# A change to a kernel

A Trainium2 kernel in raw Bass. Each change is traced through the code before it is run; then its result is given, and at the end why.

## The inputs

From the reference program:

~~~python
kernel_name = 'mk_gnn_preln_d1_gnn_r32_bc9a25'
~~~

The reference program's inputs, by name, type and shape:

~~~text
x: float32 [3125, 64]
src: int32 [53125]
dst: int32 [53125]
edge_attr_64: float32 [53125, 64]
L0_gnn_u: float32 [1, 16]
L0_gnn_W1a: float32 [128, 128]
L0_gnn_b1a: float32 [128]
L0_gnn_W1b: float32 [64, 128]
L0_gnn_b1b: float32 [64]
L0_gnn_W2a: float32 [128, 128]
L0_gnn_b2a: float32 [128]
L0_gnn_W2b: float32 [64, 128]
L0_gnn_b2b: float32 [64]
L0_gnn_Wr: float32 [64, 128]
L0_gnn_br: float32 [64]
~~~

## The kernel

This version passes the check below. Parts that the changes do not touch are left out, as marked.

~~~python
import math
# ... lines 2 to 8 stand in the diff
    HID = 128
    EP = edges_T.shape[1]
    GE, BE, K = 1024, 512, 8
    NG, NBK, NP = EP // GE, EP // BE, EP // GE // 2
# ... lines 13 to 19 stand in the diff
    PAIRS = [8, 8, 5, 3, 2]
    NPH = len(PAIRS)
    STARTS = [sum(PAIRS[:ph]) for ph in range(NPH + 1)]
    assert STARTS[-1] == NP
    def expected(ph):
# ... lines 25 to 40 stand in the diff
        m = min(3, TPR // C[ph])
        for b0 in range(0, NB, m):
            rounds.append((ph, b0, min(m, NB - b0)))
    first_round = [min(r for r, v in enumerate(rounds) if v[0] == ph) for ph in range(NPH)] + [len(rounds)]
    NT0 = first_round[NPH - 1]
    RR = 4
    TILES_A_GROUP = 20
    after = [[] for _ in range(NG)]
# ... lines 49 to 58 left out
    with ExitStack() as ctx:
        def sb(name, shape, dt=f32):
            return ctx.enter_context(nc.sbuf_tensor(name, shape, dt))
        def sem(name):
            return ctx.enter_context(nc.semaphore(name))
        ident = sb("ident", [128, 128])
# ... lines 65 to 67 left out
        place = sb("place", [128, 1])
        rec_mark = sb("rec_mark", [128, 1])
        marks = sb("marks", [128, BN])
# ... lines 71 to 77 stand in the diff
        wc = sb("wc", [HID, HID])
        w2r = sb("w2r", [HID, D])
        z_bias = sb("z_bias", [HID, 1])
        v_row = sb("v_row", [1, HID])
        bias_row = sb("bias_row", [1, D])
        w1b, w2a_r, w2a_h, w2b = (wl[0:D, k * 128:(k + 1) * 128] for k in range(4))
        wrz, wrh = wl[0:D, 512:512 + D], wl[0:D, 576:576 + D]
        b2a, b1b, b2b = wl[:, 640:641], wl[0:D, 641:642], wl[0:D, 642:643]
        br = wl[0:1, 648:648 + D]
        xs = sb("xs", [BN, NB, D])
        xc = sb("xc", [BN, NB, D])
        h = sb("h", [BN, NB, D])
        stat = sb("stat", [BN, 4, NB])
        hT = sb("hT", [D + 1, N])
# ... lines 92 to 104 stand in the diff
        srcq = sb("srcq", [128, NG, K])
        srci = sb("srci", [128, NG, K])
        mark = sb("mark", [128, NG, K])
        limit = sb("limit", [128, NG, K])
# ... lines 109 to 112 left out
        pos = sb("pos", [128, 3, PK])
        pos_i = sb("pos_i", [128, PB, K], i32)
# ... lines 115 to 121 stand in the diff
        sums = sb("sums", [BN, NB, RW])
        tot = sb("tot", [BN, 2, 3, RW])
        cnt = sb("cnt", [BN, 2, 3, 4])
        sbar = sb("sbar", [BN, 2, 3, HID])
# ... lines 126 to 129 left out
        slots_dram = nc.dram_tensor("slots_dram", (SLOTS, RW), f32, kind="Internal").ap()
        proj_dram = nc.dram_tensor("proj_dram", (N, HID), f32, kind="Internal").ap()
# ... lines 132 to 134 left out
        pg = flat_rows[:, 3400:3400 + HID]
        s_ea = flat_rows[:, 3600:3600 + HID]
        s_miss = flat_rows[0:1, 3800:3800 + 3 * BN]
        s_onehot = pay[:].rearrange("p u k w -> p (u k w)")[:, 0:NB * BN].rearrange("p (b i) -> p b i", b=NB)
        dst_at = sb("dst_at", [128, 1], i32)
        dst_all = sb("dst_all", [128, NG * K], i32)
        bank = ctx.enter_context(nc.psum_tensor("bank", [128, 8, 512], f32))
        RANK = bank[:, 6, 0:NQ]
# ... lines 143 to 150 stand in the diff
            bc="windows_checked", bt="check_transposed", ct="counts_transposed", bd="least_count",
            oh2="sum_onehot_made", ag="round_summed", tk="round_taken",
            xh="h_part_made", xhe="h_part_added", zh="z_h_made", zhe="z_h_evacuated",
            sb="mean_made", sT="mean_transposed", sTe="mean_T_evacuated", z="z_made", za="z_added", zr="z_relu",
            o="out_made", oe="out_added", out="out_stored", flag="flag_set")
        S = {k: sem(v) for k, v in names.items()}
# ... lines 157 to 171 stand in the diff
        def region(ph, b, m):
            first = BEGIN[ph] + b * C[ph] * 128
            return slots_dram[first:first + m * C[ph] * 128, :].rearrange("(v p t) w -> p v t w", p=128, t=C[ph])
# ... lines 175 to 177 left out
        def scatters_of(u, g):
            return 16 * K * len(range(u, g, PB))
        def loads_of_ring(r):
            return 16 * (r // RR + 1)
# ... lines 182 to 196 stand in the diff
                if g >= EB:
                    sp.wait_ge(S["H"], g - EB + 1)
# ... lines 199 to 236 stand in the diff
                if r == first_round[ph]:
                    for u in range(PB):
                        sp.wait_ge(s_sc[u], scatters_of(u, 2 * STARTS[ph + 1]))
# ... lines 240 to 251 stand in the diff
                    load_round(r)
                    loaded = r + 1
# ... lines 254 to 257 left out
            for upto in OUT_AT:
                hi = tails[upto - 1][1] + tails[upto - 1][2]
                sp.wait_ge(S["oe"], upto)
                sp.dma_start(o_v[:, lo:hi, :], ot[:, lo:hi, :]).then_inc(S["out"], 16)
                lo = hi
            sp.wait_ge(S["out"], 16 * len(OUT_AT))
            sp.wait_ge(S["flag"], 1)
            is_bad = sp.value_load(flag[0:1, 0:1], min_val=0, max_val=1)
            with sp.If(is_bad > 0):
                for half in range(2):
                    with sp.Fori(0, NG * K) as t:
                        sp.wait_ge(L["use"], t + (half * NG * K + 1))
                        sp.dma_start(s_ea[WS:128, :], edges_T[:, bass.ds(t * 128, 128)]).then_inc(L["ea"], 16)
                sp.wait_ge(L["oe"], NB)
                sp.dma_start(o_v, ot[:]).then_inc(L["out"], 16)
                sp.wait_ge(L["out"], 16)
        @block.gpsimd
        def _(pool):
            G = nc.gpsimd
            def count(t, pattern, first, down):
# ... lines 278 to 288 stand in the diff
            G.memset(restart[:, :, 0:1], 0.0).then_inc(S["const"], 1)
            G.memset(below[:], 1.0)
            G.memset(not_below[:], 1.0)
            G.memset(ones_row[:], 1.0)
            for ph in range(NPH):
                count(base[:, ph, 0:NB], [[C[ph] * 128, NB]], BEGIN[ph] - 1, 0)
            G.memset(base[:, :, NB:NQ], BIG).then_inc(S["id"], 1)
            pool.wait_ge(S["id"], 4)
            G.affine_select(out=below[:], in_=below[:], compare_op=ALU.is_gt, fill=0.0, base=0,
# ... lines 298 to 304 stand in the diff
                u = g % PB
                if g % 2 == 0 and g // 2 in STARTS:
                    pool.wait_ge(s_fill[STARTS.index(g // 2)], 16)
# ... lines 308 to 313 left out
            pool.wait_ge(S["flag"], 1)
            is_bad = pool.value_load(flag[0:1, 0:1], min_val=0, max_val=1)
# ... lines 316 to 321 stand in the diff
                        pool.sem_inc(L["gate"], 1)
                        pool.indirect_dma_start(out=pg, out_offset=None, in_=proj_dram,
                                                in_offset=bass.IndirectOffsetOnAxis(ap=dst_at[:, 0:1], axis=0)).then_inc(L["pg"], 16)
        @block.vector
        def _(dve):
            V = nc.vector
            done = [0]
            def link(ins):
                done[0] += 1
                ins.then_inc(S["v"], 1)
                dve.wait_ge(S["v"], done[0])
            parts = ((0, EARLY_CHUNKS), (EARLY_CHUNKS, NB))
            def center(part):
                b0, b1 = parts[part]
# ... lines 336 to 338 left out
                V.tensor_tensor(xc[:, b0:b1, :], xs[:, b0:b1, :], stat[:, 0, b0:b1].unsqueeze(2).to_broadcast((BN, b1 - b0, D)),
                                ALU.subtract).then_inc(S["xc"], 1)
            def variance(part):
                b0, b1 = parts[part]
                dve.wait_ge(S["sq"], part + 1)
                link(V.tensor_reduce(stat[:, 1, b0:b1], ot[:, b0:b1, :], axis=AX.X, op=ALU.add))
                V.tensor_scalar(stat[:, 1, b0:b1], stat[:, 1, b0:b1], 1.0 / D, EPS, ALU.mult, ALU.add).then_inc(S["var"], 1)
            def make_h(part):
                b0, b1 = parts[part]
                dve.wait_ge(S["sd"], part + 1)
                link(V.reciprocal(stat[:, 3, b0:b1], stat[:, 2, b0:b1]))
# ... lines 350 to 363 stand in the diff
            link(V.tensor_scalar(srci[:], srci[:], MAGIC, -MAGIC, ALU.add, ALU.add))
            link(V.tensor_scalar(srci[:], srci[:], float(BN - 1), None, ALU.min))
            link(V.scalar_tensor_tensor(srcq[:], srci[:], -float(NB), src_in[:], ALU.mult, ALU.add))
# ... lines 367 to 381 left out
            def ranks_b(i):
                dve.wait_ge(S["rk"], i + 1)
                V.tensor_tensor(slot_t[:], incl[:], by_bucket(RANK), ALU.add).then_inc(S["rs"], 1)
# ... lines 385 to 389 left out
                for g in (2 * i, 2 * i + 1):
# ... lines 391 to 394 left out
                    V.tensor_copy(pos_i[:, u, :], pos[:, 2, (g % 2) * K:(g % 2 + 1) * K]).then_inc(S["pos"], 1)
            def onehot(g):
# ... lines 397 to 405 stand in the diff
                n = m * C[ph]
                dve.wait_ge(s_rows[r % RR], loads_of_ring(r))
                if r >= 2:
                    dve.wait_ge(S["ag"], r - 1)
                V.tensor_tensor(oh2[:, r % 2, 0:n, :], marks[:].unsqueeze(1).to_broadcast((128, n, BN)),
                                round_tiles(r)[:, :, MARK].unsqueeze(2).to_broadcast((128, n, BN)), ALU.is_equal).then_inc(S["oh2"], 1)
# ... lines 412 to 414 left out
            def take(r):
                ph, b0, m = rounds[r]
                dve.wait_ge(S["ag"], r + 1)
                if ph == 0:
                    V.tensor_copy(sums[:, b0:b0 + m, :], summed(r)).then_inc(S["tk"], 1)
                else:
                    dve.wait_ge(S["tk"], first_round[ph])
                    V.tensor_tensor(sums[:, b0:b0 + m, :], sums[:, b0:b0 + m, :], summed(r), ALU.add).then_inc(S["tk"], 1)
            def check_ranks(ph):
                dve.wait_ge(S["rkd"], STARTS[ph + 1])
                link(V.tensor_tensor(region_fill[:], RANK[0:1, :], base[:, ph, :], ALU.subtract))
# ... lines 426 to 454 stand in the diff
                if i and i in STARTS:
                    check_ranks(STARTS.index(i) - 1)
# ... lines 457 to 462 left out
                if i == 0:
                    center(1)
                    variance(1)
# ... lines 466 to 477 stand in the diff
                        if r >= 1:
                            take(r - 1)
            check_ranks(NPH - 1)
# ... lines 481 to 488 left out
            V.tensor_reduce(stat[:, 0, 0:1], sums[:, :, MARK], axis=AX.X, op=ALU.min).then_inc(S["bc"], 1)
# ... lines 490 to 528 left out
                    V.tensor_copy(flag[:], bad[:, 15:16]).then_inc(S["bd"], 1)
# ... lines 530 to 538 left out
            with dve.If(is_bad > 0):
# ... lines 540 to 545 left out
                dve.sem_inc(L["use"], 1)
                for half in range(2):
                    with dve.Fori(0, NG * K) as t:
                        dve.wait_ge(L["use"], t + (half * NG * K + 1))
                        V.tensor_copy(dst_at[:], dst_all[:, bass.ds(t, 1)]).then_inc(L["stage"], 1)
# ... lines 551 to 553 left out
                    for b in range(NB):
                        last = V.tensor_copy(sums[:, b, half * 64:half * 64 + 65], slow_acc(b))
# ... lines 556 to 577 left out
        def _(act):
            A = nc.scalar
            act.wait_ge(S["ones"], 1)
            A.activation(warm[:], place[0:1, :], ACT.Sqrt)
            parts = ((0, EARLY_CHUNKS), (EARLY_CHUNKS, NB))
            def squares(part):
                b0, b1 = parts[part]
                act.wait_ge(S["xc"], part + 1)
                A.activation(ot[:, b0:b1, :], xc[:, b0:b1, :], ACT.Square).then_inc(S["sq"], 1)
                act.wait_ge(S["sq"], part + 1)
                A.activation(xc[:, b0:b1, :], xc[:, b0:b1, :], ACT.Relu).then_inc(S["rx"], 1)
            def deviation(part):
                b0, b1 = parts[part]
                act.wait_ge(S["var"], part + 1)
                A.activation(stat[:, 2, b0:b1], stat[:, 1, b0:b1], ACT.Sqrt).then_inc(S["sd"], 1)
# ... lines 593 to 605 stand in the diff
                if g >= PB:
                    act.wait_ge(s_sc[u], scatters_of(u, g))
                b = 2 * (g % 2)
                A.activation(pay[:, u, :, 0:HID], bank[:, b:b + 2, :].rearrange("p b (k h) -> p (b k) h", h=HID), ACT.Relu).then_inc(S["rl"], 1)
# ... lines 610 to 641 stand in the diff
                    act.wait_ge(S["sT"], q + 1)
                    if q >= 2:
                        act.wait_ge(S["z"], q - 1)
                    A.copy(sbarT[:, q % 2, 0:m * BN], bank[:, 7, 0:m * BN]).then_inc(S["sTe"], 1)
                if q >= 2:
# ... lines 647 to 650 left out
                    A.activation(z1T[:, q % 2, 0:m * BN], zt[:, q % 2, 0:m * BN], ACT.Relu).then_inc(S["zr"], 1)
            act.wait_ge(S["flag"], 1)
# ... lines 653 to 658 stand in the diff
                        A.activation(s_row[:, 0:HID], bank[:, 0, 0:HID], ACT.Relu).then_inc(L["r"], 1)
                for b in range(NB):
                    act.wait_ge(L["za"], b + 1)
                    A.activation(z1T[:, 0, 0:BN], zt[:, 0, 0:BN], ACT.Relu).then_inc(L["zr"], 1)
        @block.tensor
        def _(pe):
            T = nc.tensor
            I = ident
            pe.wait_ge(S["id"], 2)
            def transpose_h(a, b0, n):
                if a >= 3:
                    pe.wait_ge(S["hTe"], a - 2)
# ... lines 671 to 689 stand in the diff
                T.matmul(RANK, ones_row[:], base[:, ph, :], start=True, stop=True, skip_group_check=True)
            def ranks_before(i):
                pe.wait_ge(S["rc"], i + 1)
                T.matmul(RANK, below[:], rowcnt[:], start=False, stop=True, skip_group_check=True).then_inc(S["rk"], 1)
            def ranks_on(i):
                pe.wait_ge(S["rs"], i + 1)
# ... lines 696 to 718 stand in the diff
                    for t in range(C[ph]):
                        n = v * C[ph] + t
                        last = T.matmul(bank[0:BN, 4 + r % 2, v * RW:(v + 1) * RW], oh2[:, r % 2, n, :], rows[:, r % RR, n, :],
                                        start=(t == 0), stop=(t == C[ph] - 1), skip_group_check=True)
# ... lines 723 to 744 stand in the diff
            for i in range(NP):
                if i and i in STARTS:
# ... lines 747 to 790 stand in the diff
                    last = T.transpose(bank[:, 7, v * BN:(v + 1) * BN], sbar[:, q % 2, v, :], I[0:BN, 0:BN])
                last.then_inc(S["sT"], 1)
            def z1(q):
                r, b0, m = tails[q]
                pe.wait_ge(S["sTe"], q + 1)
                if q == 0:
                    pe.wait_ge(S["rl"], NG)
                if q >= 2:
                    pe.wait_ge(S["za"], q - 1)
                T.matmul(bank[:, 2 + q % 2, 0:m * BN], wc[:], sbarT[:, q % 2, 0:m * BN], start=True, stop=True).then_inc(S["z"], 1)
            def outs(q):
# ... lines 802 to 805 left out
                for v in range(m):
                    last = T.matmul(bank[0:BN, q % 2, v * D:(v + 1) * D], z1T[:, q % 2, v * BN:(v + 1) * BN], w2r[:], start=True, stop=True,
                                    skip_group_check=True)
                last.then_inc(S["o"], 1)
            for q in range(NJ + 3):
                if q < NJ:
                    sum_round(NT0 + q)
                if q == 0:
                    pe.wait_ge(S["bc"], 2)
                    pe.wait_ge(S["rkf"], NPH)
                    T.transpose(bank[0:1, 6, 256:256 + BN], stat[:, 0, 0:1], I[0:BN, 0:BN]).then_inc(S["ct"], 1)
# ... lines 817 to 820 left out
                if 3 <= q:
                    outs(q - 3)
# ... lines 823 to 833 stand in the diff
                        for b in range(NB):
                            last = T.matmul(slow_acc(b), s_onehot[:, b, :], s_row[:, half * 64:half * 64 + 65], start=(first and b % 7 == 0),
                                            stop=False, skip_group_check=True)
                        last.then_inc(L["use"], 1)
                    if half:
                        pe.wait_ge(L["sums"], 1)
# ... lines 840 to 842 left out
                for b in range(NB):
                    pe.wait_ge(L["mean"], b + 1)
                    T.transpose(bank[:, 0, 0:BN], sbar[:, 0, 0, :], I[0:BN, 0:BN])
                    T.transpose(bank[0:1, 1, 0:BN], cnt[:, 0, 0, 3:4], I[0:BN, 0:BN]).then_inc(L["meanT"], 1)
# ... lines 847 to 851 left out
def kernel(**inputs):
# ... lines 853 to 856 left out
    x, src, dst, edges = (np.asarray(inputs[k]) for k in ("x", "src", "dst", "edge_attr_64"))
    w = {k[7:]: np.asarray(v) for k, v in inputs.items() if k.startswith("L0_gnn_")}
    N, D = x.shape
    E = src.shape[0]
    EP = -(-E // 2048) * 2048
# ... lines 862 to 865 left out
    edges_T = np.zeros((D, EP), np.float32)
    edges_T[:, :E] = edges.T
    blocks = dstp.reshape(-1, 512)
    w_early = np.concatenate([w["W1a"].T[:D], w["b1a"][None], w["W1a"].T[D:]])
    w_late = np.zeros((128, 712), np.float32)
# ... lines 871 to 876 left out
    w_late[:, 640] = w["b2a"]
    w_late[:D, 641] = w["b1b"]
    w_late[:D, 642] = w["b2b"]
# ... lines 880 to 886 stand in the diff
        a = np.ascontiguousarray(a)
        arrays[f"in_{name}"] = a
        args.append(nc.dram_tensor(f"in_{name}", a.shape, mybir.dt.from_np(a.dtype), kind="ExternalInput").ap())
# ... lines 890 to 893 left out
~~~

## The check

Each version is built for the chip and then run in the instruction-level simulator with its race detector on. The run must end, and the outputs must be finite and agree with the reference within bounds. A version can fail by a data race, a semaphore race, a deadlock, NaN or inf, wrong values, a read of memory that it has not written, or a refusal by the build. The simulator fills memory that was never written with NaN and refuses most reads of bytes that still belong to an earlier tile.

## Change 1, to the kernel above

~~~diff
--- before.py
+++ after.py
@@ -2,7 +2,7 @@
 from contextlib import ExitStack
 import concourse.bass as bass
 from concourse import mybir
-def gnn_layer(nc, x_chunks, x, src_cols, dst, dst_first, dst_first_col, dst_blocks, dst_cols, edges_T, w_early, w_late, out):
+def gnn_layer(nc, x_chunks, x, src_cols, dst, dst_blocks, dst_cols, edges_T, w_early, w_late, out):
     f32, i32, bf16 = mybir.dt.float32, mybir.dt.int32, mybir.dt.bfloat16
     ALU, ACT, AX = mybir.AluOpType, mybir.ActivationFunctionType, mybir.AxisListType
     N, D = x.shape
@@ -13,7 +13,13 @@
     E_REAL = 53125
     NB, BN = 25, 125
     NQ, PK = NB + 1, 2 * K
-    WS = 64
+    WS, HB = 64, 256
+    NW, KW = EP // HB, GE // HB
+    LEAD = 24
+    STEP, CARRY = N * HB // E_REAL, 17
+    assert (STEP * CARRY + 1) * E_REAL == N * HB * CARRY
+    def window(j):
+        return min(max(STEP * j + j // CARRY - LEAD, 0), N - WS)
     MAGIC = 1.5 * 2 ** 23
     BIG = float(2 ** 18)
     EPS = 1e-5
@@ -25,16 +31,15 @@
         edges = min(E_REAL, STARTS[ph + 1] * 2 * GE) - STARTS[ph] * 2 * GE
         return edges / NB
     C = [math.ceil((expected(ph) + 4 * math.sqrt(expected(ph))) / 128) for ph in range(NPH)]
-    LEAST = [max(0, math.floor((expected(ph) - 4.5 * math.sqrt(expected(ph))) / 128)) for ph in range(NPH)]
-    ROOM = [C[ph] - LEAST[ph] for ph in range(NPH)]
+    LEAST = [2 * math.floor((expected(ph) - 4.5 * math.sqrt(expected(ph))) / 2) for ph in range(NPH)]
+    ROOM = [C[ph] * 128 - LEAST[ph] for ph in range(NPH)]
+    assert all(0 < r <= 256 for r in ROOM)
     BEGIN = [sum(C[:ph]) * NB * 128 for ph in range(NPH)]
     SLOTS = sum(C) * NB * 128
     RW = HID + 1
     MARK = HID
     EARLY_CHUNKS = 2
-    EARLY_BLOCKS = 6
-    REACH = EARLY_CHUNKS * BN - WS
-    EB, DB, WB, PB = 3, 2, 6, 4
+    EB, DB, WB, PB = 3, 3, 2, 4
     TPR = 12
     rounds = []
     for ph in range(NPH):
@@ -71,7 +76,7 @@
         bucket_row = sb("bucket_row", [128, NQ])
         restart = sb("restart", [128, NQ, PK])
         base = sb("base", [1, NPH, NQ])
-        zeros = sb("zeros", [128, max(ROOM) * RW])
+        zeros = sb("zeros", [128, 2 * RW])
         warm = sb("warm", [1, 1])
         we_in = sb("we_in", [128, HID])
         wl = sb("wl", [128, 712])
@@ -92,13 +97,11 @@
         pst = sb("pst", [BN, NB, HID])
         xr = sb("xr", [BN, NB, D])
         zh = sb("zh", [HID, NB * BN])
-        first_in = sb("first_in", [WS, NBK], i32)
-        first_f = sb("first_f", [WS, NBK])
-        first_i = sb("first_i", [1, NBK], i32)
-        lane = sb("lane", [WS, NBK])
-        cols_in = sb("cols_in", [NBK, BE], i32)
-        col_first = sb("col_first", [NBK, 1], i32)
-        col_stat = sb("col_stat", [NBK, 6])
+        starts = sb("starts", [WS, 13 * CARRY])
+        lane = sb("lane", [WS, NW])
+        cols_in = sb("cols_in", [NBK, 2, HB], i32)
+        block_no = sb("block_no", [NBK, 2])
+        col_stat = sb("col_stat", [NBK, 6, 2])
         bad = sb("bad", [1, 16])
         flag = sb("flag", [1, 1], i32)
         src_in = sb("src_in", [128, NG, K], i32)
@@ -115,7 +118,7 @@
         region_fill = sb("region_fill", [1, NQ])
         dstb = sb("dstb", [WS, DB, GE], i32)
         eo = sb("eo", [128, EB, GE])
-        pw = sb("pw", [128, WB, HID])
+        pw = sb("pw", [128, WB, KW, HID])
         pay = sb("pay", [128, PB, K, RW])
         rows = sb("rows", [128, RR, TPR, RW])
         oh2 = sb("oh2", [128, 2, TPR, BN])
@@ -143,8 +146,8 @@
         names = dict(
             zero="zeros_made", id="identity_made", const="constants_made", v="vector_step",
             xc="x_centered", sq="squares", var="variance_made", sd="deviation", rx="relu_of_centered", h="h_made",
-            hTt="h_transposed", hTe="hT_evacuated", p="projection_made", pe="projection_evacuated",
-            first="window_starts_made", n0="window_starts_as_int", lane="lanes_made", ones="ones_row_set",
+            hTt="h_transposed", hTe="hT_evacuated",
+            lane="lanes_made", ones="ones_row_set", pw="window_projected", pc="window_copied",
             wm="weights_combined", we="combined_evacuated",
             oh="onehot_made", H="hidden_made", rl="hidden_relu", pos="slots_ready",
             rc="row_counts", rk="ranks_made", rs="ranks_read", rkd="ranks_moved_on", rkf="ranks_checked",
@@ -157,15 +160,13 @@
         s_x = [sem("x_loaded_0"), sem("x_loaded_1")]
         s_xr = sem("x_rows_loaded")
         s_w = [sem("early_weights_loaded"), sem("edge_weights_loaded"), sem("late_weights_loaded")]
-        s_first, s_src, s_chk = sem("window_starts_loaded"), sem("src_loaded"), sem("check_loaded")
+        s_src, s_chk = sem("src_loaded"), sem("check_loaded")
         s_ea_in = [sem(f"edges_loaded_{u}") for u in range(EB)]
         s_dst = [sem(f"dst_loaded_{u}") for u in range(DB)]
-        s_pj = [sem("projection_stored_0"), sem("projection_stored_1")]
-        s_pw = [sem(f"window_loaded_{u}") for u in range(WB)]
         s_fill = [sem(f"regions_cleared_{ph}") for ph in range(NPH)]
         s_sc = [sem(f"rows_scattered_{u}") for u in range(PB)]
         s_rows = [sem(f"regions_loaded_{u}") for u in range(RR)]
-        L = {k: sem("slow_" + k) for k in ("dst", "ea", "pg", "H", "r", "hot", "use", "acc", "sums", "stage", "iota", "gate",
+        L = {k: sem("slow_" + k) for k in ("dst", "ea", "pg", "H", "r", "hot", "use", "acc", "sums", "stage", "iota", "gate", "p", "pe", "pj",
                                            "mean", "meanT", "meanTe", "z", "za", "zr", "o", "oe", "step", "out")}
         def slow_acc(b):
             return bank[0:BN, 4 + b // 7, (b % 7) * 65:(b % 7) * 65 + 65]
@@ -182,15 +183,18 @@
         xh_parts = [(a, min(7, NB - a)) for a in range(0, NB, 7)]
         zh_parts = [(a, min(4, NB - a)) for a in range(0, NB, 4)]
         hT_parts = [(2 + 4 * a, min(4, NB - 2 - 4 * a)) for a in range(6)]
+        def hT_part_of(node):
+            chunk = node // BN
+            return 1 if chunk < EARLY_CHUNKS else 2 + (chunk - EARLY_CHUNKS) // 4
         hT_bucket = hT[0:D, :].rearrange("d (i b) -> d b i", b=NB)
         tails = [(r, *rounds[r][1:]) for r in range(NT0, len(rounds))]
         NJ = len(tails)
+        Z_AT = 9
         OUT_AT = [3, 6, NJ]
         block = ctx.enter_context(nc.Block())
         @block.sync
         def _(sp):
             sp.dma_start(xs[:, 0:EARLY_CHUNKS, :], x_chunks[:, 0:EARLY_CHUNKS, :]).then_inc(s_x[0], 16)
-            sp.dma_start(first_in[:], dst_first).then_inc(s_first, 16)
             sp.dma_start(src_in[:].rearrange("p g k -> p (g k)"), src_cols).then_inc(s_src, 16)
             sp.dma_start(we_in[0:D + 1, :], w_early[0:D + 1, :]).then_inc(s_w[0], 16)
             def load_edges(g):
@@ -199,38 +203,29 @@
                 sp.dma_start(eo[WS:128, g % EB, :], edges_T[:, g * GE:(g + 1) * GE]).then_inc(s_ea_in[g % EB], 16)
             def load_dst(g):
                 if g >= DB:
-                    sp.wait_ge(S["oh"], 2 * (g - DB + 1))
+                    sp.wait_ge(S["oh"], KW * (g - DB + 1))
                 sp.dma_start(dstb[:, g % DB, :], dst[g * GE:(g + 1) * GE].rearrange("(o e) -> o e", o=1).to_broadcast((WS, GE))
                              ).then_inc(s_dst[g % DB], 16)
-            def load_windows(g):
-                for j in (2 * g, 2 * g + 1):
-                    if j >= WB:
-                        sp.wait_ge(S["H"], (j - WB) // 2 + 1)
-                    n0 = sp.value_load(first_i[0:1, j:j + 1], min_val=0, max_val=N - WS)
-                    sp.dma_start(pw[0:WS, j % WB, :], proj_dram[bass.ds(n0, WS), :]).then_inc(s_pw[j % WB], 16)
+            def load_edge_weights(u):
+                sp.dma_start(pw[WS:128, u, :, :], w_early[WS + 1:WS + 1 + D, :].unsqueeze(1).to_broadcast((D, KW, HID))).then_inc(s_w[1], 16)
+            def clear(ph):
+                n = ROOM[ph] // 2
+                per = slots_dram[BEGIN[ph]:BEGIN[ph] + NB * C[ph] * 128, :].rearrange("(b s) w -> b s w", b=NB)
+                sp.dma_start(per[:, LEAST[ph]:, :].rearrange("b (p t) w -> p b (t w)", t=2),
+                             zeros[0:n, :].unsqueeze(1).to_broadcast((n, NB, 2 * RW))).then_inc(s_fill[ph], 16)
             load_dst(0)
             load_edges(0)
-            sp.dma_start(pw[WS:128, :, :], w_early[WS + 1:WS + 1 + D, :].unsqueeze(1).to_broadcast((D, WB, HID))).then_inc(s_w[1], 16)
-            sp.dma_start(xs[:, EARLY_CHUNKS:NB, :], x_chunks[:, EARLY_CHUNKS:NB, :]).then_inc(s_x[1], 16)
+            load_edge_weights(0)
+            sp.wait_ge(S["zero"], 1)
+            clear(0)
             load_dst(1)
             load_edges(1)
+            load_edge_weights(1)
+            sp.dma_start(xs[:, EARLY_CHUNKS:NB, :], x_chunks[:, EARLY_CHUNKS:NB, :]).then_inc(s_x[1], 16)
+            load_dst(2)
             load_edges(2)
-            def clear(ph):
-                u = ROOM[ph]
-                per = slots_dram[BEGIN[ph]:BEGIN[ph] + NB * C[ph] * 128, :].rearrange("(b s) w -> b s w", b=NB)
-                sp.dma_start(per[:, LEAST[ph] * 128:, :].rearrange("b (p t) w -> p b (t w)", t=u),
-                             zeros[:, 0:u * RW].unsqueeze(1).to_broadcast((128, NB, u * RW))).then_inc(s_fill[ph], 16)
-            sp.wait_ge(S["n0"], 1)
-            sp.wait_ge(s_pj[0], 16)
-            load_windows(0)
-            sp.wait_ge(S["zero"], 1)
-            clear(0)
-            load_windows(1)
-            load_dst(2)
-            load_windows(2)
             sp.dma_start(wl[:], w_late).then_inc(s_w[2], 16)
-            sp.dma_start(cols_in[:], dst_blocks).then_inc(s_chk, 16)
-            sp.dma_start(col_first[:], dst_first_col).then_inc(s_chk, 16)
+            sp.dma_start(cols_in[:].rearrange("p a e -> p (a e)"), dst_blocks).then_inc(s_chk, 16)
             sp.dma_start(xr[:], x.rearrange("(i b) f -> i b f", b=NB)).then_inc(s_xr, 16)
             def load_round(r):
                 ph, b0, m = rounds[r]
@@ -240,12 +235,10 @@
                 if r >= RR:
                     sp.wait_ge(S["ag"], r - RR + 1)
                 sp.dma_start(round_tiles(r).rearrange("p (v t) w -> p v t w", t=C[ph]), region(ph, b0, m)).then_inc(s_rows[r % RR], 16)
-            sp.wait_ge(s_pj[1], 16)
             loaded = 0
             for g in range(3, NG):
                 load_dst(g)
                 load_edges(g)
-                load_windows(g)
                 if g % 4 == 3 and g // 4 + 1 < NPH:
                     clear(g // 4 + 1)
                 for r in after[g - 1]:
@@ -278,11 +271,13 @@
                 return G.iota(t, pattern=pattern, base=first, channel_multiplier=down, allow_small_or_imprecise_dtypes=True)
             G.memset(ident[:], 0.0).then_inc(S["id"], 1)
             count(place[:], [[0, 1]], 0, 1).then_inc(S["ones"], 1)
-            pool.wait_ge(S["ones"], 1)
+            count(starts[:].rearrange("p (a b) -> p a b", b=CARRY), [[HB, 13], [STEP, CARRY]], -LEAD, 0).then_inc(S["lane"], 1)
+            pool.wait_ge(S["id"], 1)
+            G.affine_select(out=ident[:], in_=ident[:], compare_op=ALU.not_equal, fill=1.0, base=0,
+                            pattern=[[-1, 128]], channel_multiplier=1).then_inc(S["id"], 1)
+            pool.wait_ge(S["id"], 2)
             G.memset(hT[D:D + 1, :], 1.0).then_inc(S["ones"], 1)
             pool.wait_ge(S["ones"], 2)
-            G.affine_select(out=ident[:], in_=ident[:], compare_op=ALU.not_equal, fill=1.0, base=0,
-                            pattern=[[-1, 128]], channel_multiplier=1).then_inc(S["id"], 1)
             count(bucket_row[:], [[1, NQ]], 0, 0).then_inc(S["const"], 1)
             G.memset(restart[:], 1.0).then_inc(S["id"], 1)
             pool.wait_ge(S["id"], 3)
@@ -298,7 +293,7 @@
                             pattern=[[1, 128]], channel_multiplier=-1)
             G.affine_select(out=not_below[:], in_=not_below[:], compare_op=ALU.is_ge, fill=0.0, base=0,
                             pattern=[[-1, 128]], channel_multiplier=1).then_inc(S["const"], 1)
-            G.memset(zeros[:], 0.0).then_inc(S["zero"], 1)
+            count(block_no[:], [[1, 2]], 0, 2)
             count(rec_mark[:], [[0, 1]], 1, 1)
             count(marks[:], [[1, BN]], 1, 0).then_inc(S["const"], 1)
             for g in range(NG):
@@ -316,6 +311,7 @@
             with pool.If(is_bad > 0):
                 G.iota(node_row.rearrange("p (b i) -> p b i", b=NB), pattern=[[1, NB], [NB, BN]], base=0, channel_multiplier=0,
                        allow_small_or_imprecise_dtypes=True).then_inc(L["iota"], 1)
+                pool.wait_ge(L["pj"], 16)
                 for half in range(2):
                     with pool.Fori(0, NG * K) as t:
                         pool.wait_ge(L["stage"], t + (half * NG * K + 1))
@@ -350,14 +346,13 @@
                 dve.wait_ge(S["rx"], part + 1)
                 V.tensor_tensor(h[:, b0:b1, :], xc[:, b0:b1, :], stat[:, 3, b0:b1].unsqueeze(2).to_broadcast((BN, b1 - b0, D)),
                                 ALU.mult).then_inc(S["h"], 1)
+            V.memset(zeros[:], 0.0).then_inc(S["zero"], 1)
             center(0)
-            dve.wait_ge(s_first, 16)
-            V.tensor_scalar(first_f[:, 0:EARLY_BLOCKS], first_in[:, 0:EARLY_BLOCKS], float(REACH), None, ALU.min)
-            link(V.tensor_scalar(first_f[:, EARLY_BLOCKS:NBK], first_in[:, EARLY_BLOCKS:NBK], float(N - WS), None, ALU.min))
+            dve.wait_ge(S["ones"], 1)
+            dve.wait_ge(S["lane"], 1)
+            link(V.tensor_scalar(lane[:], starts[:, 0:NW], 0.0, float(N - WS), ALU.max, ALU.min))
             variance(0)
-            V.tensor_copy(first_i[:], first_f[0:1, :]).then_inc(S["n0"], 1)
-            dve.wait_ge(S["ones"], 2)
-            link(V.tensor_scalar(lane[:], first_f[:], place[0:WS, :], None, ALU.add))
+            link(V.tensor_scalar(lane[:], lane[:], place[0:WS, :], None, ALU.add))
             make_h(0)
             dve.wait_ge(s_src, 16)
             link(V.tensor_scalar(srci[:], src_in[:], 1.0 / NB, 0.5 / NB - 0.5, ALU.mult, ALU.add))
@@ -397,9 +392,9 @@
                 dve.wait_ge(s_dst[g % DB], 16 * (g // DB + 1))
                 if g >= EB:
                     dve.wait_ge(S["H"], g - EB + 1)
-                for a in range(2):
-                    j = 2 * g + a
-                    V.tensor_scalar(eo[0:WS, g % EB, a * BE:(a + 1) * BE], dstb[:, g % DB, a * BE:(a + 1) * BE], lane[:, j:j + 1], None,
+                for a in range(KW):
+                    j = KW * g + a
+                    V.tensor_scalar(eo[0:WS, g % EB, a * HB:(a + 1) * HB], dstb[:, g % DB, a * HB:(a + 1) * HB], lane[:, j:j + 1], None,
                                     ALU.is_equal).then_inc(S["oh"], 1)
             def hots(r):
                 ph, b0, m = rounds[r]
@@ -426,29 +421,35 @@
                 link(V.tensor_reduce(bad[:, 2 + 2 * ph:3 + 2 * ph], region_fill[:, 0:NB], axis=AX.X, op=ALU.max))
                 link(V.tensor_reduce(bad[:, 3 + 2 * ph:4 + 2 * ph], region_fill[:, 0:NB], axis=AX.X, op=ALU.min))
                 link(V.tensor_scalar(bad[:, 2 + 2 * ph:3 + 2 * ph], bad[:, 2 + 2 * ph:3 + 2 * ph], C[ph] * 128 + 0.5, None, ALU.is_gt))
-                V.tensor_scalar(bad[:, 3 + 2 * ph:4 + 2 * ph], bad[:, 3 + 2 * ph:4 + 2 * ph], LEAST[ph] * 128 - 0.5, None, ALU.is_lt
+                V.tensor_scalar(bad[:, 3 + 2 * ph:4 + 2 * ph], bad[:, 3 + 2 * ph:4 + 2 * ph], LEAST[ph] - 0.5, None, ALU.is_lt
                                 ).then_inc(S["rkf"], 1)
                 dve.wait_ge(S["rkf"], ph + 1)
             def check_windows():
-                dve.wait_ge(s_chk, 32)
-                V.tensor_reduce(col_stat[:, 0:1], cols_in[:], axis=AX.X, op=ALU.max)
-                V.tensor_reduce(col_stat[:, 1:2], cols_in[:], axis=AX.X, op=ALU.min)
-                link(V.tensor_scalar(col_stat[:, 2:3], col_first[:], float(N - WS), None, ALU.min))
-                link(V.tensor_scalar(col_stat[0:EARLY_BLOCKS, 2:3], col_stat[0:EARLY_BLOCKS, 2:3], float(REACH), None, ALU.min))
-                link(V.tensor_tensor(col_stat[:, 3:4], col_stat[:, 0:1], col_stat[:, 2:3], ALU.subtract))
-                link(V.tensor_scalar(col_stat[:, 3:4], col_stat[:, 3:4], float(1 - WS), None, ALU.add))
-                link(V.tensor_tensor(col_stat[:, 4:5], col_stat[:, 2:3], col_stat[:, 1:2], ALU.subtract))
-                V.tensor_tensor(col_stat[:, 5:6], col_stat[:, 3:4], col_stat[:, 4:5], ALU.max).then_inc(S["bc"], 1)
+                dve.wait_ge(s_chk, 16)
+                dve.wait_ge(S["const"], 4)
+                first = col_stat[:, 2, :]
+                V.tensor_reduce(col_stat[:, 0, :], cols_in[:], axis=AX.X, op=ALU.max)
+                V.tensor_reduce(col_stat[:, 1, :], cols_in[:], axis=AX.X, op=ALU.min)
+                link(V.tensor_scalar(first, block_no[:], 1.0 / CARRY, 0.5 / CARRY - 0.5, ALU.mult, ALU.add))
+                link(V.tensor_scalar(first, first, MAGIC, -MAGIC, ALU.add, ALU.add))
+                link(V.scalar_tensor_tensor(first, block_no[:], float(STEP), first, ALU.mult, ALU.add))
+                link(V.tensor_scalar(first, first, -float(LEAD), 0.0, ALU.add, ALU.max))
+                link(V.tensor_scalar(first, first, float(N - WS), None, ALU.min))
+                link(V.tensor_tensor(col_stat[:, 3, :], col_stat[:, 0, :], first, ALU.subtract))
+                link(V.tensor_scalar(col_stat[:, 3, :], col_stat[:, 3, :], float(1 - WS), None, ALU.add))
+                link(V.tensor_tensor(col_stat[:, 4, :], first, col_stat[:, 1, :], ALU.subtract))
+                link(V.tensor_tensor(col_stat[:, 4, :], col_stat[:, 3, :], col_stat[:, 4, :], ALU.max))
+                V.tensor_reduce(col_stat[:, 5, 0:1], col_stat[:, 4, :], axis=AX.X, op=ALU.max).then_inc(S["bc"], 1)
             def windows_verdict():
                 dve.wait_ge(S["bt"], 1)
-                link(V.tensor_reduce(bad[:, 0:1], bank[0:1, 7, 0:NBK], axis=AX.X, op=ALU.max))
+                link(V.tensor_reduce(bad[:, 0:1], bank[0:1, 5, 0:NBK], axis=AX.X, op=ALU.max))
                 V.tensor_scalar(bad[:, 0:1], bad[:, 0:1], 0.5, None, ALU.is_gt).then_inc(S["bd"], 1)
             def add_h_part(a):
                 b0, n = xh_parts[a]
                 dve.wait_ge(S["xh"], a + 1)
                 if a == 0:
                     dve.wait_ge(s_xr, 16)
-                V.tensor_tensor(xr[:, b0:b0 + n, :], xr[:, b0:b0 + n, :], bank[0:BN, 7, 0:n * D].rearrange("p (b f) -> p b f", f=D),
+                V.tensor_tensor(xr[:, b0:b0 + n, :], xr[:, b0:b0 + n, :], bank[0:BN, 4, 0:n * D].rearrange("p (b f) -> p b f", f=D),
                                 ALU.add).then_inc(S["xhe"], 1)
             dve.wait_ge(S["const"], 2)
             for i in range(NP):
@@ -466,12 +467,12 @@
                     make_h(1)
                     dve.wait_ge(S["const"], 4)
                     link(V.reciprocal(rec_mark[:], rec_mark[:]))
+                if i == 1:
+                    check_windows()
                 if i == 2:
-                    check_windows()
-                if i == 3:
                     windows_verdict()
-                if 4 <= i < 4 + len(xh_parts):
-                    add_h_part(i - 4)
+                if 3 <= i < 3 + len(xh_parts):
+                    add_h_part(i - 3)
                 for g in (2 * i, 2 * i + 1):
                     for r in after[g]:
                         hots(r)
@@ -593,13 +594,11 @@
             def evacuate_hT(a, b0, n):
                 act.wait_ge(S["hTt"], a)
                 A.copy(hT[0:D, b0 * BN:(b0 + n) * BN], bank[0:D, 4 + a % 2, 0:n * BN]).then_inc(S["hTe"], 1)
-            def evacuate_p(a, b0, n):
-                act.wait_ge(S["p"], a)
-                A.copy(pst[:, b0:b0 + n, :], bank[0:BN, 7, 0:n * HID].rearrange("p (b h) -> p b h", h=HID)).then_inc(S["pe"], 1)
-            def store_p(part):
-                b0, b1 = parts[part]
-                act.wait_ge(S["pe"], 1 if part == 0 else 1 + len(hT_parts))
-                act.dma_start(proj_dram[b0 * BN:b1 * BN, :].rearrange("(j p) h -> p j h", p=BN), pst[:, b0:b1, :]).then_inc(s_pj[part], 16)
+            def copy_window(g):
+                act.wait_ge(S["pw"], g + 1)
+                if g >= WB:
+                    act.wait_ge(S["H"], g - WB + 1)
+                A.copy(pw[0:WS, g % WB, :, :], bank[0:WS, 7, :].rearrange("p (k h) -> p k h", h=HID)).then_inc(S["pc"], 1)
             def relu(g):
                 u = g % PB
                 act.wait_ge(S["H"], g + 1)
@@ -610,32 +609,33 @@
             squares(0)
             deviation(0)
             evacuate_hT(1, 0, EARLY_CHUNKS)
-            evacuate_p(1, 0, EARLY_CHUNKS)
-            store_p(0)
+            copy_window(0)
+            copy_window(1)
             relu(0)
             squares(1)
             deviation(1)
+            copy_window(2)
+            relu(1)
             for a, (b0, n) in enumerate(hT_parts):
                 evacuate_hT(2 + a, b0, n)
-                evacuate_p(2 + a, b0, n)
-                if a == 2:
-                    relu(1)
-            store_p(1)
+            copy_window(3)
             relu(2)
             act.wait_ge(S["wm"], 1)
-            A.copy(wc[:], bank[:, 7, 0:HID])
-            A.copy(w2r[:], bank[:, 7, 128:128 + D])
-            A.activation(z_bias[:], bank[:, 7, 192:193], ACT.Identity, bias=b2a)
-            A.activation(v_row[:], bank[0:1, 7, 320:320 + HID], ACT.Identity, scale=-1.0)
-            A.copy(bias_row[:], bank[0:1, 7, 256:256 + D]).then_inc(S["we"], 1)
+            A.copy(wc[:], bank[:, 4, 0:HID])
+            A.copy(w2r[:], bank[:, 4, 128:128 + D])
+            A.activation(z_bias[:], bank[:, 4, 192:193], ACT.Identity, bias=b2a)
+            A.activation(v_row[:], bank[0:1, 4, 320:320 + HID], ACT.Identity, scale=-1.0)
+            A.copy(bias_row[:], bank[0:1, 4, 256:256 + D]).then_inc(S["we"], 1)
             act.wait_ge(S["we"], 1)
             for g in range(3, NG):
+                if g + 1 < NG:
+                    copy_window(g + 1)
                 relu(g)
-                if g % 2 == 0 and 0 <= g // 2 - 8 < len(zh_parts):
-                    a = g // 2 - 8
+                if Z_AT <= g < Z_AT + len(zh_parts):
+                    a = g - Z_AT
                     b0, n = zh_parts[a]
                     act.wait_ge(S["zh"], a + 1)
-                    A.activation(zh[:, b0 * BN:(b0 + n) * BN], bank[:, 7, 0:n * BN], ACT.Identity, bias=z_bias[:]).then_inc(S["zhe"], 1)
+                    A.activation(zh[:, b0 * BN:(b0 + n) * BN], bank[:, 5, 0:n * BN], ACT.Identity, bias=z_bias[:]).then_inc(S["zhe"], 1)
             for q in range(NJ + 2):
                 if q < NJ:
                     r, b0, m = tails[q]
@@ -653,6 +653,11 @@
             is_bad = act.value_load(flag[0:1, 0:1], min_val=0, max_val=1)
             with act.If(is_bad > 0):
                 act.dma_start(dst_all[:], dst_cols).then_inc(L["dst"], 16)
+                for b in range(NB):
+                    act.wait_ge(L["p"], b + 1)
+                    A.copy(pst[:, b, :], bank[0:BN, b % 2, 0:HID]).then_inc(L["pe"], 1)
+                act.wait_ge(L["pe"], NB)
+                act.dma_start(proj_dram.rearrange("(j p) h -> p j h", p=BN), pst[:]).then_inc(L["pj"], 16)
                 for half in range(2):
                     with act.Fori(0, NG * K) as t:
                         act.wait_ge(L["H"], t + (half * NG * K + 1))
@@ -671,19 +676,20 @@
                 for v in range(n):
                     last = T.transpose(bank[0:D, 4 + a % 2, v * BN:(v + 1) * BN], h[:, b0 + v, :], I[0:BN, 0:BN])
                 last.then_inc(S["hTt"], 1)
-            def project(a, b0, n):
-                pe.wait_ge(S["hTe"], a)
-                if a >= 2:
-                    pe.wait_ge(S["pe"], a - 1)
-                for v in range(n):
-                    last = T.matmul(bank[0:BN, 7, v * HID:(v + 1) * HID], hT[:, (b0 + v) * BN:(b0 + v + 1) * BN], we_in[0:D + 1, :],
-                                    start=True, stop=True, skip_group_check=True)
-                last.then_inc(S["p"], 1)
+            def project_windows(g):
+                pe.wait_ge(S["hTe"], hT_part_of(window(KW * g + KW - 1) + WS - 1))
+                if g:
+                    pe.wait_ge(S["pc"], g)
+                for k in range(KW):
+                    n0 = window(KW * g + k)
+                    last = T.matmul(bank[0:WS, 7, k * HID:(k + 1) * HID], hT[:, n0:n0 + WS], we_in[0:D + 1, :], start=True, stop=True,
+                                    skip_group_check=True)
+                last.then_inc(S["pw"], 1)
             pe.wait_ge(S["h"], 1)
             transpose_h(1, 0, EARLY_CHUNKS)
             pe.wait_ge(s_w[0], 16)
             pe.wait_ge(S["ones"], 2)
-            project(1, 0, EARLY_CHUNKS)
+            project_windows(0)
             def ranks_from(ph):
                 if ph:
                     pe.wait_ge(S["rkf"], ph)
@@ -696,23 +702,26 @@
                 T.matmul(RANK, not_below[:], rowcnt[:], start=False, stop=True, skip_group_check=True).then_inc(S["rkd"], 1)
             def hidden(g):
                 u = g % EB
-                if g < 1:
-                    pe.wait_ge(s_w[1], 16)
+                if g < WB:
+                    pe.wait_ge(s_w[1], 16 * (g + 1))
                 pe.wait_ge(s_ea_in[u], 16 * (g // EB + 1))
+                pe.wait_ge(S["pc"], g + 1)
                 if g >= 2:
                     pe.wait_ge(S["rl"], g - 1)
-                for a in range(2):
-                    j = 2 * g + a
-                    pe.wait_ge(S["oh"], j + 1)
-                    pe.wait_ge(s_pw[j % WB], 16 * (j // WB + 1))
-                    for k in range(4):
-                        e0 = a * BE + k * 128
-                        last = T.matmul(bank[:, 2 * (g % 2) + a, k * HID:(k + 1) * HID], eo[:, u, e0:e0 + 128], pw[:, j % WB, :],
-                                        start=True, stop=True, skip_group_check=True)
+                for k in range(K):
+                    a = k // (K // KW)
+                    if k % (K // KW) == 0:
+                        pe.wait_ge(S["oh"], KW * g + a + 1)
+                    last = T.matmul(bank[:, 2 * (g % 2) + k // 4, (k % 4) * HID:(k % 4 + 1) * HID], eo[:, u, k * 128:(k + 1) * 128],
+                                    pw[:, g % WB, a, :], start=True, stop=True, skip_group_check=True)
                 last.then_inc(S["H"], 1)
             def sum_round(r):
                 ph, b0, m = rounds[r]
                 pe.wait_ge(S["oh2"], r + 1)
+                if r == 0:
+                    pe.wait_ge(S["xhe"], len(xh_parts))
+                if r == 1:
+                    pe.wait_ge(S["zhe"], len(zh_parts))
                 if r >= 2:
                     pe.wait_ge(S["tk"], r - 1)
                 for v in range(m):
@@ -723,22 +732,21 @@
                 last.then_inc(S["ag"], 1)
             def h_part(a):
                 b0, n = xh_parts[a]
-                if a == 0:
-                    pe.wait_ge(S["bd"], 1)
-                else:
+                pe.wait_ge(S["we"], 1)
+                if a:
                     pe.wait_ge(S["xhe"], a)
                 for v in range(n):
-                    o_b = bank[0:BN, 7, v * D:(v + 1) * D]
+                    o_b = bank[0:BN, 4, v * D:(v + 1) * D]
                     T.matmul(o_b, hT_bucket[:, b0 + v, :], wrh, start=True, stop=False, skip_group_check=True)
                     last = T.matmul(o_b, ones_row[:, 0:BN], bias_row[:], start=False, stop=True, skip_group_check=True)
                 last.then_inc(S["xh"], 1)
             def z_part(a):
                 b0, n = zh_parts[a]
                 if a == 0:
-                    pe.wait_ge(S["xhe"], len(xh_parts))
+                    pe.wait_ge(S["bd"], 1)
                 else:
                     pe.wait_ge(S["zhe"], a)
-                T.matmul(bank[:, 7, 0:n * BN].rearrange("p (b i) -> p b i", i=BN), w2a_h, hT_bucket[:, b0:b0 + n, :], start=True, stop=True,
+                T.matmul(bank[:, 5, 0:n * BN].rearrange("p (b i) -> p b i", i=BN), w2a_h, hT_bucket[:, b0:b0 + n, :], start=True, stop=True,
                          skip_group_check=True).then_inc(S["zh"], 1)
             pe.wait_ge(S["const"], 3)
             ranks_from(0)
@@ -747,44 +755,40 @@
                     ranks_from(STARTS.index(i))
                 ranks_before(i)
                 for g in (2 * i, 2 * i + 1):
+                    if g + 1 < NG:
+                        project_windows(g + 1)
                     hidden(g)
                     if g % 2 == 0:
                         ranks_on(i)
-                    if g == 0:
+                    if g == 1:
                         pe.wait_ge(S["h"], 2)
-                        for a, (b0, n) in enumerate(hT_parts[:3]):
+                        for a, (b0, n) in enumerate(hT_parts):
                             transpose_h(2 + a, b0, n)
-                            project(2 + a, b0, n)
-                    if g == 1:
-                        for a, (b0, n) in enumerate(hT_parts[3:]):
-                            transpose_h(5 + a, b0, n)
-                            project(5 + a, b0, n)
+                    if g == 2:
+                        pe.wait_ge(s_w[2], 16)
+                        pe.wait_ge(S["hTe"], 1 + len(hT_parts))
+                        T.matmul(bank[:, 4, 0:HID], w1b, w2a_r, start=True, stop=True, skip_group_check=True)
+                        T.matmul(bank[:, 4, 128:128 + D], w2b, wrz, start=True, stop=True, skip_group_check=True)
+                        T.matmul(bank[:, 4, 192:193], w2a_r, b1b, start=True, stop=True, skip_group_check=True)
+                        T.matmul(bank[0:1, 4, 320:320 + HID], b1b, w2a_r, start=True, stop=True, skip_group_check=True)
+                        T.matmul(bank[0:1, 4, 256:256 + D], b2b, wrz, start=True, stop=False, skip_group_check=True)
+                        T.matmul(bank[0:1, 4, 256:256 + D], I[0:1, 0:1], br, start=False, stop=True, skip_group_check=True).then_inc(S["wm"], 1)
+                    if g == 4:
+                        pe.wait_ge(S["bc"], 1)
+                        T.transpose(bank[0:1, 5, 0:NBK], col_stat[:, 5, 0:1], I[0:NBK, 0:NBK]).then_inc(S["bt"], 1)
+                    if g % 2 == 1 and 3 <= i < 3 + len(xh_parts):
+                        h_part(i - 3)
+                    if Z_AT <= g < Z_AT + len(zh_parts):
+                        z_part(g - Z_AT)
                     for r in after[g]:
                         sum_round(r)
-                if i == 1:
-                    pe.wait_ge(s_w[2], 16)
-                    pe.wait_ge(S["pe"], 1 + len(hT_parts))
-                    T.matmul(bank[:, 7, 0:HID], w1b, w2a_r, start=True, stop=True, skip_group_check=True)
-                    T.matmul(bank[:, 7, 128:128 + D], w2b, wrz, start=True, stop=True, skip_group_check=True)
-                    T.matmul(bank[:, 7, 192:193], w2a_r, b1b, start=True, stop=True, skip_group_check=True)
-                    T.matmul(bank[0:1, 7, 320:320 + HID], b1b, w2a_r, start=True, stop=True, skip_group_check=True)
-                    T.matmul(bank[0:1, 7, 256:256 + D], b2b, wrz, start=True, stop=False, skip_group_check=True)
-                    T.matmul(bank[0:1, 7, 256:256 + D], I[0:1, 0:1], br, start=False, stop=True, skip_group_check=True).then_inc(S["wm"], 1)
-                if i == 3:
-                    pe.wait_ge(S["bc"], 1)
-                    pe.wait_ge(S["we"], 1)
-                    T.transpose(bank[0:1, 7, 0:NBK], col_stat[:, 5:6], I[0:NBK, 0:NBK]).then_inc(S["bt"], 1)
-                if 4 <= i < 4 + len(xh_parts):
-                    h_part(i - 4)
-                if 8 <= i < 8 + len(zh_parts):
-                    z_part(i - 8)
             for r in left_over:
                 sum_round(r)
             def transposes(q):
                 r, b0, m = tails[q]
                 pe.wait_ge(S["sb"], q + 1)
                 if q == 0:
-                    pe.wait_ge(S["zhe"], len(zh_parts))
+                    pe.wait_ge(S["pc"], NG)
                 else:
                     pe.wait_ge(S["sTe"], q)
                 for v in range(m):
@@ -823,11 +827,16 @@
             pe.wait_ge(S["flag"], 1)
             is_bad = pe.value_load(flag[0:1, 0:1], min_val=0, max_val=1)
             with pe.If(is_bad > 0):
+                for b in range(NB):
+                    if b >= 2:
+                        pe.wait_ge(L["pe"], b - 1)
+                    T.matmul(bank[0:BN, b % 2, 0:HID], hT[:, b * BN:(b + 1) * BN], we_in[0:D + 1, :], start=True, stop=True).then_inc(L["p"], 1)
+                pe.wait_ge(L["pe"], NB)
                 for half in range(2):
                     def slow_tile(t, first):
                         pe.wait_ge(L["ea"], t * 16 + (half * NG * K * 16 + 16))
                         pe.wait_ge(L["pg"], t * 16 + (half * NG * K * 16 + 16))
-                        T.matmul(bank[:, 0, 0:HID], s_ea[WS:128, :], pw[WS:128, 0, :], start=True, stop=False, skip_group_check=True)
+                        T.matmul(bank[:, 0, 0:HID], s_ea[WS:128, :], pw[WS:128, 0, 0, :], start=True, stop=False, skip_group_check=True)
                         T.matmul(bank[:, 0, 0:HID], I[:], pg, start=False, stop=True, skip_group_check=True).then_inc(L["H"], 1)
                         pe.wait_ge(L["r"], t + (half * NG * K + 1))
                         pe.wait_ge(L["hot"], t + (half * NG * K + 1))
@@ -880,7 +889,7 @@
     w_late[0, 648:712] = w["br"]
     host = dict(
         x_chunks=x.reshape(25, 125, D).transpose(1, 0, 2), x=x, src_cols=srcp.reshape(-1, 128).T, dst=dstp,
-        dst_first=np.broadcast_to(blocks[:, 0], (64, blocks.shape[0])), dst_first_col=blocks[:, :1], dst_blocks=blocks,
+        dst_blocks=blocks,
         dst_cols=dstp.reshape(-1, 128).T, edges_T=edges_T, w_early=w_early, w_late=w_late)
     arrays, args = {}, []
     for name, a in host.items():
~~~

### Trace

**Step 1. The diff in order.**
- Signature and host dict: `dst_first`, `dst_first_col` leave.
- Constants: `HB`=256, `NW`, `KW`, `STEP`, `CARRY`, `window(j)`. `LEAST`/`ROOM` now count rows. `DB` 2→3, `WB` 6→2.
- SBUF: `zeros` [128, 2·129], `starts`, `lane`, `cols_in`, `block_no`, `col_stat`, `dstb`, `pw` [128,2,4,128].
- Semaphores: `p`, `pe`, `first`, `n0`, `s_pj`, `s_pw`, `s_first` leave; `pw`, `pc` and slow `p`, `pe`, `pj` come.
- Sync: no window loads; `load_edge_weights(u)` twice on `s_w[1]`; `clear` by row pairs; new order.
- Pool: `starts`, `block_no`; the `ident` step moves; `zeros` moves to Vector; the slow path waits `L["pj"]`.
- Vector: lanes from `starts`, four one-hots per group, check on halves, verdict in bank 5, h parts in bank 4.
- Scalar: `copy_window` from bank 7; weights from bank 4; z from bank 5; slow projection.
- Tensor: `project_windows`, new bank use, waits in `sum_round`, slow projection.

**Step 2. Constants.** EP = 26·2048 = 53248, so NG=52, NBK=104, NW=208, KW=4. STEP = 800000//53125 = 15. The assert holds: (15·17+1)·53125 = 13,600,000 = 800000·17. `starts` at j=17a+b holds 256a+15b−24, which equals 15j + j//17 − 24. 13·17=221 covers 208. The clamp to 0..3061 agrees with `window`.

**Step 3. `clear`.** Phase 0: 16384/25 = 655.36 expected, C=6, LEAST=540, ROOM=228, n=114. Phase 2: C=4, LEAST=318, ROOM=194. Phase 3: 384−174=210. Phase 4: 256−102=154. All are even and at most 256, so n ≤ 128 and t=2 divides. Is anything below LEAST left unwritten? `check_ranks` compares the minimum with `LEAST[ph] - 0.5`, so a shortage goes to the slow path. `zeros` is written by the first Vector instruction, and Sync waits `S["zero"]` before `clear(0)`.

**Step 4. Pool.** `ones` counts 1 (place) and 2 (hT row) without the former wait between. Pool waits `id` 2 before the second, and the affine_select carrying it was issued after `place`. A Pool instruction completes when all eight cores have signalled, and each core takes instructions in turn, so the order stands. `block_no` precedes `marks`, whose `const` 4 Vector awaits in `check_windows`. `lane` is incremented once, at `starts`, and awaited at 1.

**Step 5. Vector arithmetic.** The check computes j/17 + 0.5/17 − 0.5 and rounds: j=0 gives −0.47→0, j=16 gives 0.47→0, j=17 gives 0.53→1. With `block_no` = 2p+t this matches the two halves of row p. Each dependent step is linked. `cols_in` [104,2,256] reduces to [104,2]. Its DMA is alone on `s_chk`, so 16 is the right wait.

**Step 6. Projection pipeline.** g=0: window(3)+63 = 84, chunk 0, hTe 1. g=2: 141+63=204, chunk 1, hTe 1. g=3: 201+63=264, chunk 2, hTe 2, with the transposes issued at g=1 before `project_windows(3)`. The last, j=207, ends at 3124, inside hT. Bank 7 is rewritten only after `wait_ge(S["pc"], g)`. `copy_window(g)` writes slot g%2 after H ≥ g−1, that is after `hidden(g-2)`; `hidden(g)` waits pc g+1. Each 64×512 fp32 result fills exactly one bank.

**Step 7. Is there a cycle at the start?** Scalar: copy 0, copy 1, relu 0, squares(1), deviation(1), copy 2, relu 1, six hT copies, copy 3, relu 2. Tensor: project 0, ranks_before, project 1, hidden 0, project 2, hidden 1, transposes, project 3, hidden 2. Copy 1 needs project 1, ahead of hidden 0; copy 2 needs project 2 and H 1. A middle trip, g=10: project 11 needs pc 11, given by `copy_window(10)` in Scalar's trip g=9. The last, g=51, projects nothing. No cycle in the printed order; the Vector lines around `onehot` are left out.

**Step 8. Banks 4 and 5.** The weight products at g==2 wait hTe 7. Scalar evacuates bank 4 before `we`, which `h_part` awaits; later parts wait `xhe`. The check transpose at g==4 uses bank 5 after the hT copies, and `z_part(0)` waits `bd`. `sum_round(0)` waits xhe 4 and `sum_round(1)` zhe 7. The z parts run at g=9..15, and phase 0 is filled by g=15. The `after` list is left out, but the phase-0 load waits for all scatters through g=15. Tail transposes in bank 7 wait pc 52.

**Step 9. The edge weights.** Formerly one DMA filled all `pw[WS:128]` and `hidden(0)` waited 16. Now:

`load_edge_weights(0)` … `clear(0)`, `load_dst(1)`, `load_edges(1)`, `load_edge_weights(1)`

and both end in `.then_inc(s_w[1], 16)`. Tensor does `pe.wait_ge(s_w[1], 16 * (g + 1))`: 16 for g=0, 32 for g=1. Does anything make the first complete before the second is issued? Sync's only wait between them is `S["zero"]`, from a Vector memset that knows nothing of `s_w[1]`. `load_dst(1)` has g<DB, and `load_edges(1)` has g below EB=3, so its `H` wait is not taken. Both transfers can be in flight together.

Issue order on the Sync queue is not completion order. The Trainium skill, on DMA bandwidth and descriptors, says that a DMA's 16 counts engines finishing independently, and that two DMAs in flight on one semaphore can let a wait for the first pass on increments of the second. So the value 16 can be met while part of `pw[64:128,0]` has not landed, and `hidden(0)` would read it.

Do `hidden(0)`'s other waits close this? `s_ea_in[0]`, `pc` and `oh` concern other DMAs or engines. `s_ea_in[0]` belongs to a transfer issued before the weights, which proves nothing about them. Nothing closes it.

**Step 10. Is it the code's usual habit?** The other shared DMA semaphores are different. `S["out"]` is awaited only at the full 48, and the old `s_chk` was awaited only at its total of 32. `s_ea_in`, `s_dst`, `s_rows` and `s_x` are split per slot or part, and reuse is gated by consumers. Here a partial value is awaited while two increments are unordered. g=1's 32 is sound.

**Step 11. Slow path and space.** The slow projection waits pe b−1 per bank parity, stores after pe 25, and Pool waits `pj`; `pw[WS:128, 0, 0, :]` has the new rank. Space grows by about 5 KiB (`dstb` 4096, `pw` 1024, `starts` 884, less the removed tiles); the total cannot be formed, as declarations are left out.

**Step 12. Weighing.** Arithmetic, banks and handshakes close. The surviving fault is `s_w[1]`: a wait for 16 that either of two unordered DMA increments can meet, present on every schedule as a missing order. The underlying unordered read of `pw` could be reported as a data race instead, but the ambiguous wait comes first. The forecast is a semaphore race.

Verdict before the run: it fails with a semaphore race (chance of passing: 17 in 100).

### Result

The version failed with a semaphore race.

~~~text
SemaphoreRace: PE (I-4414) waits for semaphore $152 edge_weights_loaded >= 16, which can be met by SP (I-57) (incremented it to 16) and also by SP (I-62) (incremented it to 32): on hardware the wait may pass after either.
~~~

## Trying a fix

Step 9 of the trace found this fault. PE's wait for $152 edge_weights_loaded >= 16 is `hidden(0)`'s; I-57 and I-62, reaching 16 and 32, are the two `load_edge_weights` transfers. Each `pw` slot needs its own semaphore, which keeps the split loads and their early order.

~~~diff
--- before.py
+++ after.py
@@ -161,4 +161,5 @@
         s_xr = sem("x_rows_loaded")
         s_w = [sem("early_weights_loaded"), sem("edge_weights_loaded"), sem("late_weights_loaded")]
+        s_ew = [s_w[1], sem("edge_weights_loaded_1")]
         s_src, s_chk = sem("src_loaded"), sem("check_loaded")
         s_ea_in = [sem(f"edges_loaded_{u}") for u in range(EB)]
@@ -208,5 +209,5 @@
                              ).then_inc(s_dst[g % DB], 16)
             def load_edge_weights(u):
-                sp.dma_start(pw[WS:128, u, :, :], w_early[WS + 1:WS + 1 + D, :].unsqueeze(1).to_broadcast((D, KW, HID))).then_inc(s_w[1], 16)
+                sp.dma_start(pw[WS:128, u, :, :], w_early[WS + 1:WS + 1 + D, :].unsqueeze(1).to_broadcast((D, KW, HID))).then_inc(s_ew[u], 16)
             def clear(ph):
                 n = ROOM[ph] // 2
@@ -704,5 +705,5 @@
                 u = g % EB
                 if g < WB:
-                    pe.wait_ge(s_w[1], 16 * (g + 1))
+                    pe.wait_ge(s_ew[g], 16)
                 pe.wait_ge(s_ea_in[u], 16 * (g // EB + 1))
                 pe.wait_ge(S["pc"], g + 1)
~~~

Each of `s_ew[0]` and `s_ew[1]` now gets one increment of 16, and `hidden(0)` and `hidden(1)` each wait for the full count of their own slot, so no second transfer can meet either wait. WB is 2, so the two entries suffice. One semaphore is added while the change removed many. The remaining risk is a fault hidden behind the first, in the new bank 4, 5 and 7 handshakes, the Pool order of `ones`, or space; the trace found those sound, except that the space total cannot be formed. Chance of passing: 77 in 100.

The patched version passed the check.

The run confirms that one semaphore for each `pw` slot removes the reported race, and no second fault showed; the patched version was not run on a chip. This is a cure: both early loads and their overlap stay, and nothing is given up but one semaphore. The forecast says "the trace found those sound" with space as the exception, but steps 7 and 8 also left points open on left-out lines.

## Why change 1 failed

The rule that decides the case is in the Trainium skill's page on DMA bandwidth and descriptors: a partial count on a shared semaphore does not tell which of two transfers in flight has landed. An increment beyond the count is harmless if it is ordered after the wait or after the increments that the wait counted. Before the change, one DMA filled `pw[WS:128]` and its full 16 was awaited. By that page a chip can be harmed too: `hidden(0)` could read weights in slot 0 that have not landed. That was not run.

The trace in hindsight. The forecast was right, and by the right cause. Step 9 decided it and holds. Step 10's contrast holds too, since `S["out"]` is awaited at 16·3 = 48 and the old `s_chk` at 32. Step 12's doubt whether a data race would be named first is settled by the message. The patched version keeps the banks, window arithmetic and handshakes of steps 2 to 8, so the check accepts them; the slow path of step 11 is not shown to have run. Steps 7, 8 and 11 leaned on left-out lines and said so.

To carry over. When one DMA is split into several on one semaphore, look for a wait for less than the total. Such a wait is safe if the later increments are ordered after it, or after the increments that it counts. If neither holds, give each in-flight transfer its own semaphore, wait for the full total, or add the missing order.
